# A change to a kernel

A Trainium2 kernel in raw Bass. Each change is traced through the code before it is run; then its result is given, and at the end why.

## The kernel

This version passes the check below. Parts that the changes do not touch are left out, as marked.

~~~python
import concourse.bass as bass
from concourse import mybir
from contextlib import ExitStack
FP32 = mybir.dt.float32
FP32R = mybir.dt.float32r
BF16 = mybir.dt.bfloat16
U32 = mybir.dt.uint32
ALU = mybir.AluOpType
ACT = mybir.ActivationFunctionType
AXX = mybir.AxisListType.X
P = 128
H = P // 2
BATCH, SEQ, DM = 4, 1024, 256
TOK = BATCH * SEQ
NT = TOK // P
TPB = SEQ // P
KD = DM // P
LN_EPS = 1e-5
DI, NS = 512, 16
KI = DI // P
NH, HD = 16, 16
RMS_EPS = 1.1920929e-07
class Chain:
    def __init__(self, eng, sem, per_tile):
        self.eng, self.sem, self.per, self.k, self.base = eng, sem, per_tile, 0, 0
    def at(self, t):
        assert self.k in (0, self.per), (self.k, self.per)
        self.base, self.k = t * self.per, 0
    def step(self, ins):
        ins.then_inc(self.sem, 1)
        self.k += 1
        return ins
    def wait(self):
        self.eng.wait_ge(self.sem, self.base + self.k)
    def link(self, ins):
        self.step(ins)
        self.wait()
# ... lines 38 to 42 left out
def wait(eng, sem, value):
    if not isinstance(value, int) or value > 0:
        eng.wait_ge(sem, value)
# ... lines 46 to 49 left out
def interleaved(eng, tiles, steps, unroll=2):
    lags = max(lag for lag, _ in steps)
    first = -(-(lags + 2) // unroll) * unroll
    def at(tau):
        for lag, step in steps:
            if 0 <= tau - lag < tiles:
                step(tau - lag, (tau - lag) // unroll, (tau - lag) % unroll)
# ... lines 57 to 67 left out
    c["ident"] = ident = sb("ident", [P, P])
    c["one"] = one = sb("one", [P, 1])
# ... lines 70 to 109 left out
CAP = TOK + P
G = 2
NG = NT // G
def front(nc, sb, pb, sem, c, x_in, w_in_dram, w_abc_dram, w_out_dram, norm_w_dram, x1_dram, w_gate_dram, gate_b_dram,
          gathered, kept, E, fetch):
    ident, mhalf, one, neg_one, causal4 = c["ident"], c["mhalf"], c["one"], c["neg_one"], c["causal4"]
# ... lines 116 to 119 left out
    n_list = 2 * NT + E - 1
    prob_all, tile_list = kept["prob"], kept["tiles"]
    best_all, pos_f_all, moved = kept["best_at"], kept["pos_f"], kept["moved"]
# ... lines 123 to 128 left out
    x_t = sb("x_t", [P, 3, B4, DM])
# ... lines 130 to 132 left out
    rstd = sb("rstd", [P, B4])
    xn = sb("xn", [P, B4, DM])
    xnt = sb("xnt", [P, 2, KD, P])
# ... lines 136 to 169 left out
    total = sb("total", [P, B4])
    inv = sb("inv", [P, B4])
    best = sb("best", [P, B4, 8])
    best_at = sb("best_at", [P, B4, 8], U32)
# ... lines 174 to 179 left out
    pos_f = sb("pos_f", [P, B4, 2])
    pos = sb("pos", [P, 2, B4, 2], U32)
    experts = kept["experts"]
    zeros = sb("zeros", [P, DM])
    earlier = sb("earlier", [P, P], BF16)
    all_ones = sb("all_ones", [P, P], BF16)
    region = sb("region", [P, E])
    count = sb("count", [P, E])
    count_i = sb("count_i", [P, E], U32)
    n_tiles = sb("n_tiles", [P, E])
    one_e = sb("one_e", [P, E])
    end = sb("end", [P, E])
# ... lines 192 to 198 left out
    ps_y = pb("ps_y", [P, KI, P])
# ... lines 200 to 209 left out
    w_in_loaded, w_abc_loaded, w_out_loaded, w_gate_loaded, w_steps, zeroed, set_up = (sem("p_" + n) for n in (
        "w_in_loaded", "w_abc_loaded", "w_out_loaded", "w_gate_loaded", "w_steps", "zeroed", "set_up"))
    x_loaded = [sem(f"p_x_loaded{s}") for s in range(3)]
# ... lines 213 to 229 left out
    scattered = c["moved"]["r0_scattered"]
# ... lines 231 to 238 left out
    def live(ch):
        return 0 <= ch < C
    with nc.Block() as block:
        @block.sync
        def _(sp):
            def load(ch):
                wait(sp, x1_ready, B4 * (ch - 2))
                sp.dma_start(x_t[:, ch % 3], chunk(x_in, ch)).then_inc(x_loaded[ch % 3], 16)
            def store(ch):
                sp.wait_ge(x1_ready, B4 * (ch + 1))
                sp.dma_start(chunk(x1_dram, ch), x1[:, ch % 2]).then_inc(x1_stored[ch % 2], 16)
# ... lines 250 to 283 left out
            def gate(k, b):
                n = B4 * k + b
                pool.wait_ge(gated_ready, n + 1)
                pool.wait_ge(sig_ready, 2 * n + 2)
                nc.gpsimd.tensor_tensor(xi[:, k % 2, b, :], xi[:, k % 2, b, :], sig_z[:, n % 2, :],
                                        ALU.mult).then_inc(xi_ready, 1)
# ... lines 290 to 369 left out
            def gate(k, b):
                n = B4 * k + b
                dve.wait_ge(sig_ready, 2 * n + 1)
                wait(dve, st_done, k - 1)
                nc.vector.tensor_tensor(xi[:, k % 2, b, :], ps_h[0][:], sig_a[:, n % 2, :], ALU.mult).then_inc(gated_ready, 1)
# ... lines 375 to 704 left out
        def _(pe):
# ... lines 706 to 932 left out
            pe.wait_ge(entry_ready, 2)
            for i in range(2):
# ... lines 935 to 941 stand in the diff
    blocks, w_down, b_down = down
# ... lines 943 to 953 stand in the diff
    ps_x = pb(name + "ps_x", [P, KD, P])
    ps_h = [pb(f"{name}ps_h{s}", [P, width]) for s in range(2)]
    ps_ht = [pb(f"{name}ps_ht{s}", [P, blocks, P]) for s in range(2)]
    ps_y = [pb(f"{name}ps_y{s}", [P, DM]) for s in range(2)]
    x_loaded = [sem(f"{name}x_loaded{s}") for s in range(RING)]
    stored = [sem(f"{name}stored{s}") for s in range(RING)]
    xt_done, xt_ready, h_done, sig_ready, gated, h_ready, ht_done, ht_ready, y_done, y_ready = (sem(name + n) for n in (
# ... lines 961 to 966 left out
    def live(t):
        return 0 <= t < n_list
    with nc.Block() as block:
        @block.sync
        def _(sp):
            row = {}
            def load(t):
# ... lines 974 to 982 stand in the diff
            def look_up(t):
                expert.update(enumerate(entries(pe, t, 0, E - 1), t))
            def turn_x(t):
                pe.wait_ge(x_loaded[t % RING], 16 * (t // RING) + 16)
# ... lines 987 to 990 left out
            def go_up(t):
                pe.wait_ge(xt_ready, t + 1)
                wait(pe, h_ready, t - 1)
                for j in range(KD):
                    last = nc.tensor.matmul(ps_h[t % 2][:], xt[:, t % 2, j, :], w_up[:, j, bass.ts(expert[t], width)],
                                            start=(j == 0), stop=(j == KD - 1))
                last.then_inc(h_done, 1)
# ... lines 998 to 1003 left out
            def go_down(t):
                pe.wait_ge(ht_ready, t + 1)
                wait(pe, y_ready, t - 1)
                for j in range(blocks):
                    last = nc.tensor.matmul(ps_y[t % 2][:], ht[:, t % 2, j, :], w_down[:, j, bass.ts(expert[t], DM)],
                                            start=(j == 0), stop=(j == blocks - 1))
                last.then_inc(y_done, 1)
# ... lines 1011 to 1024 left out
        def _(dve):
            expert = {}
            def hide(t):
# ... lines 1028 to 1031 left out
                if relu:
                    nc.vector.tensor_tensor(h[:, t % 2, :], ps_h[t % 2][:], b_up[:, bass.ts(expert[t], width)], ALU.add).then_inc(h_ready, 1)
                else:
                    dve.wait_ge(sig_ready, t + 1)
                    nc.vector.tensor_tensor(act_g[:, t % 2, :], ps_h[t % 2][:, 0:hidden], sig[:, t % 2, :], ALU.mult).then_inc(gated, 1)
                    dve.wait_ge(gated, t + 1)
                    nc.vector.tensor_tensor(h[:, t % 2, :], ps_h[t % 2][:, hidden:2 * hidden], act_g[:, t % 2, :], ALU.mult).then_inc(h_ready, 1)
            def finish(t):
                dve.wait_ge(y_done, t + 1)
                wait(dve, stored[t % RING], 16 * (t // RING))
                if b_down is not None:
                    nc.vector.tensor_tensor(y[:, t % RING, :], ps_y[t % 2][:], b_down[:, bass.ts(expert[t], DM)], ALU.add).then_inc(y_ready, 1)
                else:
                    nc.vector.tensor_copy(y[:, t % RING, :], ps_y[t % 2][:]).then_inc(y_ready, 1)
            dve.wait_ge(*weights)
            for i in range(n_list + 3):
                late(dve, i)
                if live(i - 1):
                    hide(i - 1)
                if live(i - 3):
                    finish(i - 3)
        @block.scalar
        def _(act):
            def copy_x(t):
                act.wait_ge(xt_done, t + 1)
                wait(act, h_done, t - 1)
                nc.scalar.activation(xt[:, t % 2], ps_x[:], ACT.Copy).then_inc(xt_ready, 1)
            def sigmoid(t):
                act.wait_ge(h_done, t + 1)
                wait(act, gated, t - 1)
                nc.scalar.activation(sig[:, t % 2, :], ps_h[t % 2][:, 0:hidden], ACT.Sigmoid).then_inc(sig_ready, 1)
            def copy_h(t):
                act.wait_ge(ht_done, t + 1)
                wait(act, y_done, t - 1)
                nc.scalar.activation(ht[:, t % 2], ps_ht[t % 2][:], ACT.Relu if relu else ACT.Copy).then_inc(ht_ready, 1)
            def store(t):
                act.wait_ge(y_ready, t + 1)
                act.dma_start(outputs[t * P:(t + 1) * P, :], y[:, t % RING, :]).then_inc(stored[t % RING], 16)
            for i in range(n_list + 4):
                if live(i):
                    copy_x(i)
                if not relu and live(i - 1):
# ... lines 1074 to 1083 stand in the diff
    TG = J * P
    groups = NT // J
    QK = 2 * DM
# ... lines 1087 to 1092 left out
    turn = sb("d_turn", [P, 2, SEQ])
    x_t = sb("d_x", [P, 2, J, DM])
    ye = sb("d_ye", [P, 2, J, 2, DM])
# ... lines 1096 to 1100 left out
    rstd = sb("d_rstd", [P, J])
    bias = sb("d_bias", [P, J])
    xn = sb("d_xn", [P, J, DM])
    xnt = sb("d_xnt", [P, KD, TG])
# ... lines 1105 to 1109 left out
    ps_xnt = pb("d_ps_xnt", [P, KD, TG])
# ... lines 1111 to 1119 left out
    x_loaded = [sem(f"d_x_loaded{s}") for s in range(2)]
    gathered = c["moved"]["d_gathered"]
# ... lines 1122 to 1126 left out
    def turned(g, n, part):
        first = part * QK + n // 2 * DM
        return qkt_dram[first:first + DM, bass.ts(g, TG)].rearrange("(h e i) t -> e h i t", e=2, i=HI)[n % 2]
    def live(g):
        return 0 <= g < groups
    with nc.Block() as block:
        @block.sync
        def _(sp):
            def load(g):
                wait(sp, x2_ready, J * (g - 1))
                sp.dma_start(x_t[:, g % 2], rows(x_dram, g)).then_inc(x_loaded[g % 2], 16)
# ... lines 1138 to 1165 left out
        def _(pool):
            def gather(g, tiles):
                wait(pool, x2_ready, J * (g - 1))
                for j in tiles:
                    for i in range(2):
                        nc.gpsimd.indirect_dma_start(
                            out=ye[:, g % 2, j, i, :], out_offset=None, in_=outputs[:, :],
                            in_offset=bass.IndirectOffsetOnAxis(ap=kept["pos"][:, J * g + j, i:i + 1], axis=0)).then_inc(gathered[g % 2], 16)
# ... lines 1174 to 1352 left out
QW = 2 * P
# ... lines 1354 to 1362 left out
def attention(nc, sb, pb, sem, c, q_first, k_first, first_loaded, qkt_dram, v_dram, heads_dram, inv_dram, fetch):
    ident = c["ident"]
    pairs = BATCH * PAIRS
    NC = TPB
    VR = HD + 1
    KS = 4 * HD
    STC = 4 * P
    area = sum((NC - kc) * P for kc in range(NC))
    NST = area // STC
# ... lines 1372 to 1387 left out
    HALF = NC // 2
# ... lines 1389 to 1397 left out
    region = {(kc, h): (max(kc, HALF * h) * P, (HALF * (h + 1) - max(kc, HALF * h)) * P)
              for kc in range(NC) for h in range(kc // HALF, 2)}
    order = [[(0, 0)], [(0, 1)], [(1, 1)], [(2, 1)], [(3, 1)], [(4, 1)], [(1, 0), (3, 0)], [(2, 0), (6, 1)], [(5, 1), (7, 1)]]
    chunks, place, diagonals = [], {}, []
# ... lines 1402 to 1431 left out
    filled, set_up = sem("t_filled"), sem("t_set_up")
    qk_loaded = [first_loaded] + [sem(f"t_qk_loaded{s}") for s in range(1, RINGQ)]
    row_loaded = [sem(f"t_row_loaded{s}") for s in range(RINGQ)]
    stored = [sem(f"t_stored{s}") for s in range(2)]
# ... lines 1436 to 1438 left out
    ring = []
# ... lines 1440 to 1450 left out
    def live(p):
        return 0 <= p < pairs
    with nc.Block() as block:
        @block.sync
        def _(sp):
            def load(p):
                wait(sp, st_done, NX * (p - RINGQ) + NX)
                load_heads(sp, p, qs[p % RINGQ], ks[p % RINGQ], qkt_dram, qk_loaded[p % RINGQ])
# ... lines 1459 to 1468 left out
            def store(p):
                sp.wait_ge(att_ready, p + 1)
                sp.dma_start(heads_dram[p], att[:, p % 2, :]).then_inc(stored[p % 2], 16)
# ... lines 1472 to 1535 left out
        def _(dve):
            nc.vector.memset(row_max[:], 0.0).then_inc(filled, 1)
            nc.vector.memset(ks[0][KS:P].bitcast(FP32), 1.0).then_inc(filled, 1)
            nc.vector.memset(ps_o[:], 0.0).then_inc(filled, 1)
            dve.wait_ge(set_up, 1)
            for p in range(pairs):
                wait(dve, maxt_done, p - 1)
                for x, (head, qc, k0, keys) in enumerate(row_pieces[p % 2]):
                    dve.wait_ge(s_done, NP * p + x + 1)
                    at = head * NC + qc
                    final = k0 + keys == (qc + 1) * P
                    if k0:
                        dve.wait_ge(piece_ready, NP * p + x - 1)
                    floor = first_max[:, p % 2, at:at + 1] if k0 else -3.0e38
                    to = (row_max if final else first_max)[:, p % 2, at:at + 1]
                    masks = later[:, STC + P - keys:] if final else later[:, 0:keys]
                    nc.vector.tensor_tensor_reduce(out=seen[:, (NP * p + x) % (RS + 1), 0:keys], in0=bank_of(p, x)[:, 0:keys], in1=masks, scale=1.0,
                                                   scalar=floor, op0=ALU.add, op1=ALU.max, accum_out=to).then_inc(piece_ready, 1)
            dve.wait_ge(sums_loaded, 16 * (BATCH - 1))
            nc.vector.reciprocal(sums, sums).then_inc(inv_ready, 1)
        @block.scalar
        def _(act):
# ... lines 1558 to 1562 left out
            def exponentials(p, i):
# ... lines 1564 to 1566 left out
                base = (i % NST) * STC
                nc.scalar.activation(probs[:, p % 2, i // NST, base:base + STC], ps_st[(NX * p + i) % RT][:], ACT.Exp,
                                     scale=HD ** -0.5).then_inc(exp_ready, 1)
# ... lines 1570 to 1586 left out
        def _(pe):
# ... lines 1588 to 1618 left out
            def average(p, r):
# ... lines 1620 to 1622 left out
                steps = [lane[r] for lane in lanes]
# ... lines 1624 to 1627 left out
                for g, (head, kc, q0, width, col) in enumerate(steps):
                    _, at, first = place[kc, q0 // STC]
# ... lines 1630 to 1640 left out
            for step in range(LAST):
# ... lines 1642 to 1651 left out
                        piece(p, x)
                if j in avg_at and live(q - 1):
# ... lines 1654 to 1659 stand in the diff
    return inv_dram[b * PAIRS:(b + 1) * PAIRS].rearrange("p w (c q) -> (p w c) q", q=P)
def back(nc, sb, pb, sem, c, E, heads_dram, inv_dram, res_dram, gathered, w_o_dram, w_gate_dram, total, xnt,
# ... lines 1662 to 1668 stand in the diff
    w_gate = sb("k_w_gate", [P, KD, E])
    sums = sb("k_sums", [P, P])
    inv = sb("k_inv", [P, P])
# ... lines 1672 to 1674 left out
    res = sb("k_res", [P, R, G, DM])
    stats = sb("k_stats", [P, G, 6])
    mean_var = sb("k_mean_var", [P, 2, G, 2])
# ... lines 1678 to 1684 stand in the diff
    both = sb("k_both", [P, G + 1, E], BF16)
    free_row = sb("k_free_row", [P, E])
    row = sb("k_row", [P, G, E])
# ... lines 1688 to 1694 stand in the diff
    count = sb("k_count", [P, E])
    count_i = sb("k_count_i", [P, E], U32)
    n_tiles = sb("k_n_tiles", [P, E])
    one_e = sb("k_one_e", [P, E])
    end = sb("k_end", [P, E])
# ... lines 1700 to 1706 left out
    ps_xnt = [pb(f"k_ps_xnt{s}", [P, KD, G * P]) for s in range(2)]
# ... lines 1708 to 1712 left out
    (w_o_loaded, w_loaded, sums_loaded, inv_ready, inv_stored, set_up, scaled_ready, wo_done, x_ready, ln_steps, var_ready,
     rstd_ready, bias_ready, xn_ready, xt_done, xt_ready, logits_done,
     logits_taken, best_ready, top_steps, both_ready, rank_done, row_ready, place_steps, pos_ready, shifted_ready,
     exp_ready, list_steps, entry_ready, list_done, list_ready, padded) = (sem("n_" + n) for n in (
        "w_o_loaded", "w_loaded", "sums_loaded", "inv_ready", "inv_stored", "set_up", "scaled_ready", "wo_done", "x_ready",
        "ln_steps", "var_ready", "rstd_ready", "bias_ready", "xn_ready", "xt_done", "xt_ready", "logits_done", "logits_taken", "best_ready", "top_steps", "both_ready", "rank_done",
        "row_ready", "place_steps", "pos_ready", "shifted_ready", "exp_ready", "list_steps", "entry_ready", "list_done",
# ... lines 1720 to 1725 stand in the diff
        @block.sync
        def _(sp):
            def load(g):
                s, batch, w = g % R, g // 4, g % 4
                if g == NG - 4:
                    sp.wait_ge(inv_stored, 16)
                wait(sp, x_ready, g - R + 1)
                pairs = slice(batch * PAIRS, (batch + 1) * PAIRS)
                for kd, part in ((0, 3 - w), (1, w)):
                    cols = slice(kd * QW, (kd + 1) * QW)
                    sp.dma_start(headst[:, s, kd, :], heads_dram[pairs, part * 32:part * 32 + HD, cols]).then_inc(x_loaded[s], 16)
                    sp.dma_start(inv_t[:, s, kd, :], inv_dram[pairs, part:part + 1, cols]
                                 .broadcast_to([PAIRS, HD, QW])).then_inc(x_loaded[s], 16)
                sp.dma_start(res[:, s], res_dram[g * G * P:(g + 1) * G * P, :].rearrange("(j p) n -> p j n", p=P)).then_inc(x_loaded[s], 16)
# ... lines 1740 to 1743 left out
            for g in range(3, NG):
                if g == 7:
# ... lines 1746 to 1752 stand in the diff
            for e0 in range(0, E, 4):
                rows = nc.values_load_multi_w_load_instructions(
                    pad_row[0:1, e0:e0 + 4], engines=[sp.engine], min_val=0, max_val=(E - 1) * CAP + TOK,
                    skip_runtime_bounds_check_because="a row is a region's start and a count of at most all tokens")[1]
                for at in rows:
                    sp.dma_start(gathered[bass.ds(at, P), :], zeros[:]).then_inc(padded, 16)
            sp.wait_ge(padded, 32 * E)
        @block.gpsimd
        def _(pool):
            for tile, value in ((zeros, 0.0), (one_e, 1.0), (earlier, 1.0), (all_ones, 1.0), (both, 0.0)):
                nc.gpsimd.memset(tile[:], value).then_inc(set_up, 1)
            for tile, step, n in ((experts, 1, E), (free_row, CAP, E), (region, CAP, E)):
                nc.gpsimd.iota(tile[:], pattern=[[step, n]], base=0, channel_multiplier=0,
# ... lines 1766 to 1772 stand in the diff
                pool.wait_ge(var_ready, g + 1)
                wait(pool, xn_ready, G * (g - 1))
                nc.gpsimd.tensor_tensor(rstd[:, g % 2], var_eps[:, g % 2], mhalf[:, 0:G], ALU.pow).then_inc(rstd_ready, 1)
# ... lines 1776 to 1785 stand in the diff
                if live(tick):
                    rsqrt(tick)
                if live(tick - 3):
                    scatter(tick - 3, 1)
            for s in range(X):
                pool.wait_ge(scattered[s], 32 * G * len(range(s, NG, X)))
        @block.vector
        def _(dve):
# ... lines 1794 to 1799 left out
            def scale(g):
# ... lines 1801 to 1841 left out
            def place(g):
# ... lines 1843 to 1849 left out
                place_chain.link(nc.vector.tensor_tensor(hot_row[:], hot[:], row[:].unsqueeze(2).broadcast_to([P, G, 2, E]), ALU.mult))
                place_chain.link(nc.vector.reduce_sum(pos_f_all[:, g * G:(g + 1) * G, :], hot_row[:], AXX))
# ... lines 1852 to 1858 stand in the diff
                    measure(tick)
                if live(tick - 2):
# ... lines 1861 to 1867 left out
                if tick == NG + 1:
                    nc.vector.tensor_tensor(soft[:], logits[:], best[:, :, 0:1].broadcast_to([P, NT, E]), ALU.subtract).then_inc(shifted_ready, 1)
# ... lines 1870 to 1876 stand in the diff
            chain.link(nc.vector.tensor_tensor(count[:], free_row[:], region[:], ALU.subtract))
            chain.link(nc.vector.tensor_scalar(count_i[:], count[:], float(P - 1), None, ALU.add))
# ... lines 1879 to 1883 left out
            chain.link(nc.vector.tensor_tensor(passed[:, 1], passed[:, 0], room[:], ALU.mult))
            chain.link(nc.vector.reduce_sum(sums_of[:], passed[:], AXX))
# ... lines 1886 to 1893 stand in the diff
        @block.scalar
        def _(act):
            for kd in range(KD):
                act.dma_start(w_o[:, kd, :], w_o_dram.rearrange("(u e) n -> u e n", e=2 * HD)[:, kd * HD:(kd + 1) * HD, :]).then_inc(w_o_loaded, 16)
            act.dma_start(w_gate[:], w_gate_dram.rearrange("(k p) n -> p k n", p=P)).then_inc(w_loaded, 16)
            def normalise(g):
                act.wait_ge(bias_ready, g + 1)
# ... lines 1901 to 1908 stand in the diff
            for g in range(NG):
                if g == 2:
                    fetch(act)
                normalise(g)
                copy_x(g)
            act.wait_ge(shifted_ready, 2)
            nc.scalar.activation(soft[:], soft[:], ACT.Exp).then_inc(exp_ready, 1)
            nc.scalar.activation(soft_best[:], soft_best[:], ACT.Exp).then_inc(exp_ready, 1)
            act.wait_ge(exp_ready, 2)
        @block.tensor
        def _(pe):
# ... lines 1920 to 1927 left out
            def turn_x(g):
                wait(pe, xt_ready, g - 1)
# ... lines 1930 to 1936 stand in the diff
                wait(pe, logits_taken, g)
                for j in range(G):
# ... lines 1939 to 1963 left out
            for i in range(2):
                last = nc.tensor.matmul(ps_list[0:1, i, :], entry[:, i:i + 1], ident[:], start=True, stop=True)
# ... lines 1966 to 1975 stand in the diff
    ht = sb("f_ht", [P, 2, FB, G * P])
# ... lines 1977 to 2069 stand in the diff
    H0, F1 = w1.shape[2], w_d.shape[1]
    flat = lambda a: a.rearrange("b t m -> (b t) m")
    def scratch(name, shape):
        return nc.dram_tensor(name, shape, FP32).ap()
# ... lines 2074 to 2084 left out
        sb = lambda n, s, d=FP32: own.enter_context(nc.sbuf_tensor(name + n, s, d))
        return {"E": E, "pos": sb("pos_all", [P, NT, 2], U32), "prob": sb("prob_all", [P, NT, 2]),
                "tiles": sb("tile_list", [1, 2, 2 * NT + E - 1], U32), "best_at": sb("best_all", [P, NT, 2]),
                "pos_f": sb("pos_f_all", [P, NT, 2]), "moved": sb("moved", [P, E]), "shift": sb("shift", [P, NT, 2]),
                "experts": sb("experts", [P, E])}
    x1_dram, x2_dram, v_dram = (scratch(n, [TOK, DM]) for n in ("x1_dram", "x2_dram", "v_dram"))
# ... lines 2091 to 2098 stand in the diff
        moe0_loaded, moe1_loaded, first_loaded = sem("moe0_loaded"), sem("moe1_loaded"), sem("t_qk_loaded0")
        ahead = ExitStack()
        x_in = flat(x)
        with ExitStack() as first:
            early = lambda n, s, d=FP32: first.enter_context(nc.sbuf_tensor(n, s, d))
            c = constants(nc, keep, early, sem)
            c["moved"] = {n: [sem(f"{n}{s}") for s in range(2)] for n in ("r0_scattered", "d_gathered", "r1_scattered", "f_gathered")}
            kept = router_keep(first, "r0_", E0)
            with ExitStack() as weights:
                wsb = lambda n, s, d=FP32: weights.enter_context(nc.sbuf_tensor(n, s, d))
# ... lines 2109 to 2118 left out
        with nc.Block() as block:
            @block.gpsimd
            def _(pool):
                pool.sem_clear(range(min(used), max(used) + 1))
        wsb = lambda n, s, d=FP32: whole.enter_context(nc.sbuf_tensor(n, s, d))
        wgu_sb = wsb("wgu_sb", [P, KD, E1 * 2 * F1])
        phase(attention, c, q_first, k_first, first_loaded, qkt_dram, v_dram, headst_dram, inv_dram,
              lambda eng: load_moe1_up(eng, moe1_loaded, wgu_sb, w_gu))
        ahead.close()
# ... lines 2128 to 2142 stand in the diff
    here, picks = kept["here"][:], kept["best_at"][:].rearrange("p t i -> p (t i)")
    if i == 5:
        steps.at(0)
        steps.step(nc.vector.tensor_tensor(here, kept["experts"][:].unsqueeze(1).broadcast_to([P, 2 * NT, E]),
                                           picks.unsqueeze(2).broadcast_to([P, 2 * NT, E]), ALU.is_equal))
    if i == 7:
        steps.wait()
        steps.step(nc.vector.tensor_tensor(here, here, kept["moved"][:].unsqueeze(1).broadcast_to([P, 2 * NT, E]), ALU.mult))
    if i == 9:
        steps.wait()
        steps.step(nc.vector.reduce_sum(kept["shift"][:].rearrange("p t i -> p (t i)"), here, AXX))
    if i == 11:
# ... lines 2155 to 2167 stand in the diff
    for j in range(KD):
        eng.dma_start(w1_sb[:, j, :].rearrange("p (e h) -> p e h", h=H0),
                     w1[:, j * P:(j + 1) * P, :].rearrange("e p h -> p e h")).then_inc(loaded, 16)
    for j in range(H0 // P):
        eng.dma_start(w2_sb[:, j, :].rearrange("p (e h) -> p e h", h=DM),
                     w2[:, j * P:(j + 1) * P, :].rearrange("e p h -> p e h")).then_inc(loaded, 16)
    for dst, src in ((b1_sb, b1), (b2_sb, b2)):
        eng.dma_start(dst[:], src.rearrange("e h -> (e h)").partition_broadcast(P)).then_inc(loaded, 16)
    return 16 * (KD + H0 // P + 2)
def load_shared(eng, weights, sg, su, sd):
    w_up, w_down, loaded = weights
    FS = sg.shape[1]
    eng.dma_start(w_up[:, :, 0:FS], sg.rearrange("(k p) n -> p k n", p=P)).then_inc(loaded, 16)
# ... lines 2181 to 2216 left out
    for i, (shape, dtype) in enumerate(_OUTS):
# ... lines 2218 to 2221 left out
~~~

## The check

Each version is built for the chip and then run in the instruction-level simulator with its race detector on. The run must end, and the outputs must be finite and agree with the reference within bounds. A version can fail by a data race, a semaphore race, a deadlock, NaN or inf, wrong values, a read of memory that it has not written, or a refusal by the build. The simulator fills memory that was never written with NaN and refuses most reads of bytes that still belong to an earlier tile. The race detector takes semaphore waits and drains, with what follows from them, as order. Queue order serves between TensorE's matmuls and transposes, except in the row-tile case below; on another engine it does not order a compute instruction's write after an earlier compute instruction's read, whatever the distance. It also counts as data races, when nothing orders them, two engines on one PSUM bank and 32-partition quadrant, reads included; two matmuls from different row tiles of one tiling mode into one bank and quadrant; and two Pool instructions in which different Q7 cores both read or both write the same 16 partitions, the cores being counted from each operand's start partition. A wait on an engine's compute instruction covers its earlier compute instructions. Most reads of SBUF or PSUM bytes last written under another tensor's name are refused, padding included.

## Change 1, to the kernel above

~~~diff
--- before.py
+++ after.py
@@ -935,7 +935,7 @@
                 last = nc.tensor.matmul(ps_list[0:1, i, :], entry[:, i:i + 1], ident[:], start=True, stop=True)
             last.then_inc(list_done, 1)
 RING = 6
-def run_experts(nc, sb, pb, sem, c, name, E, gathered, outputs, kept, up, down, weights, late):
+def run_experts(nc, sb, pb, sem, c, name, E, gathered, outputs, kept, up, down, weights, late, by_row=False):
     ident = c["ident"]
     n_list = 2 * NT + E - 1
     width, w_up, b_up = up
@@ -943,11 +943,14 @@
     hidden = blocks * P
     relu = b_up is not None
     tiles = kept["tiles"]
-    x_t = sb(name + "x_t", [P, RING, DM])
+    x_t = sb(name + "x_t", [P, RING, gathered.shape[1]])
     xt = sb(name + "xt", [P, 2, KD, P])
     h = sb(name + "h", [P, 2, hidden])
     ht = sb(name + "ht", [P, 2, blocks, P])
     y = sb(name + "y", [P, RING, DM])
+    if by_row:
+        place = sb(name + "place", [P, n_list], U32)
+        place_taken = sem(name + "place_taken")
     if not relu:
         sig = sb(name + "sig", [P, 2, hidden])
         act_g = sb(name + "act_g", [P, 2, hidden])
@@ -974,9 +977,29 @@
                 if t % 4 == 0:
                     row.update(enumerate(entries(sp, t, 1, E * CAP + (E - 1) * P), t))
                 wait(sp, xt_done, t - RING + 1)
+                if by_row:
+                    wait(sp, place_taken, t - RING + 1)
                 sp.dma_start(x_t[:, t % RING, :], gathered[bass.ds(row[t], P), :]).then_inc(x_loaded[t % RING], 16)
             for t in range(n_list):
                 load(t)
+        if by_row:
+            @block.gpsimd
+            def _(pool):
+                def take_place(t):
+                    pool.wait_ge(x_loaded[t % RING], 16 * (t // RING) + 16)
+                    nc.gpsimd.tensor_copy(place[:, t:t + 1], x_t[:, t % RING, DM:DM + 1]).then_inc(place_taken, 1)
+                def send(t):
+                    pool.wait_ge(place_taken, t + 1)
+                    pool.wait_ge(y_ready, t + 1)
+                    nc.gpsimd.indirect_dma_start(out=outputs[:, :], out_offset=bass.IndirectOffsetOnAxis(ap=place[:, t:t + 1], axis=0),
+                                                 in_=y[:, t % RING, :], in_offset=None).then_inc(stored[t % RING], 16)
+                for i in range(n_list + 3):
+                    if live(i):
+                        take_place(i)
+                    if live(i - 3):
+                        send(i - 3)
+                for s in range(RING):
+                    pool.wait_ge(stored[s], 16 * len(range(s, n_list, RING)))
         @block.tensor
         def _(pe):
             expert = {}
@@ -1074,10 +1097,11 @@
                     sigmoid(i - 1)
                 if live(i - 2):
                     copy_h(i - 2)
-                if live(i - 4):
+                if not by_row and live(i - 4):
                     store(i - 4)
-            for s in range(RING):
-                act.wait_ge(stored[s], 16 * len(range(s, n_list, RING)))
+            if not by_row:
+                for s in range(RING):
+                    act.wait_ge(stored[s], 16 * len(range(s, n_list, RING)))
 def project_qkv(nc, sb, pb, sem, c, x_dram, outputs, kept, sum_dram, w_qkv_dram, rope_dram, qkt_dram, v_dram, fetch):
     ident, mhalf = c["ident"], c["mhalf"]
     J = 4
@@ -1654,6 +1678,7 @@
                     for r in avg_at[j]:
                         average(q - 1, r)
 FS = 256
+SHARED_BACK = 0
 def sums_of_batch(heads_dram, b):
     return heads_dram[b * PAIRS:(b + 1) * PAIRS].rearrange("p (w r) (c q) -> (p w) r c q", r=32, q=P)[:, HD]
 def inverse_of_batch(inv_dram, b):
@@ -1662,7 +1687,7 @@
          kept, fetch):
     ident, mhalf = c["ident"], c["mhalf"]
     tile_list, best, soft, soft_best = kept["tiles"], kept["best"], kept["soft"], kept["soft_best"]
-    best_all, pos_f_all, moved = kept["best_at"], kept["pos_f"], kept["moved"]
+    best_all, pos_f_all = kept["best_at"], kept["pos_f"]
     n_list = 2 * NT + E - 1
     R, X = 3, 5
     w_o = sb("k_w_o", [P, KD, DM])
@@ -1678,7 +1703,8 @@
     var_eps = sb("k_var_eps", [P, 2, G])
     rstd = sb("k_rstd", [P, 2, G])
     bias = sb("k_bias", [P, 2, G])
-    xn = sb("k_xn", [P, X, G, DM])
+    xn = sb("k_xn", [P, X, G, 2, DM + 1])
+    token = sb("k_token", [P, NT, 2])
     logits = sb("k_logits", [P, NT, E])
     best_at = sb("k_best_at", [P, G, 8], U32)
     hot = sb("k_hot", [P, G, 2, E])
@@ -1688,7 +1714,7 @@
     hot_row = sb("k_hot_row", [P, G, 2, E])
     pos = sb("k_pos", [P, NT, 2], U32)
     experts = kept["experts"]
-    zeros = sb("k_zeros", [P, DM])
+    zeros = sb("k_zeros", [P, DM + 1])
     earlier = sb("k_earlier", [P, P], BF16)
     all_ones = sb("k_all_ones", [P, P], BF16)
     region = sb("k_region", [P, E])
@@ -1720,6 +1746,7 @@
         "list_ready", "padded"))
     x_loaded = [sem(f"n_x_loaded{s}") for s in range(R)]
     scattered = [sem(f"n_scattered{s}") for s in range(X)]
+    places_written, spare_written = sem("n_places_written"), sem("n_spare_written")
     def live(g):
         return 0 <= g < NG
     with nc.Block() as block:
@@ -1746,7 +1773,8 @@
                     sp.wait_ge(inv_ready, 1)
                     sp.dma_start(inverse_of_batch(inv_dram, BATCH - 1), inv[:]).then_inc(inv_stored, 16)
                 load(g)
-            sp.wait_ge(set_up, 10)
+            sp.wait_ge(set_up, 11)
+            sp.wait_ge(spare_written, 1)
             for e in range(E):
                 sp.dma_start(gathered[E * CAP + e * P:E * CAP + (e + 1) * P, :], zeros[:]).then_inc(padded, 16)
             sp.wait_ge(list_ready, 1)
@@ -1766,7 +1794,11 @@
                                allow_small_or_imprecise_dtypes=True).then_inc(set_up, 1)
             nc.gpsimd.iota(place_no[:], pattern=[[0, 1]], base=0, channel_multiplier=1,
                            allow_small_or_imprecise_dtypes=True).then_inc(set_up, 1)
-            pool.wait_ge(set_up, 9)
+            nc.gpsimd.iota(token[:], pattern=[[P, NT], [TOK, 2]], base=0, channel_multiplier=1,
+                           allow_small_or_imprecise_dtypes=True).then_inc(set_up, 1)
+            pool.wait_ge(set_up, 10)
+            nc.gpsimd.iota(zeros[:, DM:DM + 1], pattern=[[0, 1]], base=2 * TOK, channel_multiplier=1,
+                           allow_small_or_imprecise_dtypes=True).then_inc(spare_written, 1)
             nc.gpsimd.affine_select(out=earlier[:], in_=earlier[:], compare_op=ALU.is_gt, fill=0.0, base=0,
                                     pattern=[[1, P]], channel_multiplier=-1).then_inc(set_up, 1)
             def rsqrt(g):
@@ -1776,10 +1808,11 @@
             def scatter(g, j):
                 if j == 0:
                     pool.wait_ge(pos_ready, g + 1)
+                    pool.wait_ge(places_written, g + 1)
                 for i in range(2):
                     nc.gpsimd.indirect_dma_start(
                         out=gathered[:, :], out_offset=bass.IndirectOffsetOnAxis(ap=pos[:, g * G + j, i:i + 1], axis=0),
-                        in_=xn[:, g % X, j, :], in_offset=None).then_inc(scattered[g % X], 16)
+                        in_=xn[:, g % X, j, i, :], in_offset=None).then_inc(scattered[g % X], 16)
             for tick in range(NG + 3):
                 if live(tick - 3):
                     scatter(tick - 3, 0)
@@ -1852,7 +1885,7 @@
                 nc.vector.tensor_copy(pos[:, g * G:(g + 1) * G, :], pos_f_all[:, g * G:(g + 1) * G, :]).then_inc(pos_ready, 1)
             scale(0)
             scale(1)
-            dve.wait_ge(set_up, 10)
+            dve.wait_ge(set_up, 11)
             for tick in range(NG + 2):
                 if live(tick):
                     add_res(tick)
@@ -1870,7 +1903,7 @@
                     nc.vector.tensor_tensor(soft_best[:], best[:, :, 0:2], best[:, :, 0:1].broadcast_to([P, NT, 2]), ALU.subtract).then_inc(shifted_ready, 1)
                 if live(tick - 2):
                     place(tick - 2)
-            chain = Chain(dve, list_steps, 11)
+            chain = Chain(dve, list_steps, 9)
             chain.at(0)
             dve.wait_ge(row_ready, 2 * NG)
             nc.vector.tensor_copy(pad_row[:], free_row[0:1, :]).then_inc(list_ready, 1)
@@ -1886,8 +1919,6 @@
             nc.vector.tensor_scalar(entry[:, 0:1], sums_of[:, 0:1], float(E - 1), None, ALU.min).then_inc(entry_ready, 1)
             nc.vector.scalar_tensor_tensor(out=entry[:, 1:2], in0=place_no[:], scalar=float(P), in1=sums_of[:, 1:2], op0=ALU.mult,
                                            op1=ALU.add).then_inc(entry_ready, 1)
-            chain.link(nc.vector.tensor_tensor(moved[:], end[:], n_tiles[:], ALU.subtract))
-            chain.link(nc.vector.scalar_tensor_tensor(out=moved[:], in0=moved[:], scalar=float(P), in1=region[:], op0=ALU.mult, op1=ALU.subtract))
             dve.wait_ge(list_done, 1)
             nc.vector.tensor_copy(tile_list[:], ps_list[0:1, :, 0:n_list]).then_inc(list_ready, 1)
             dve.wait_ge(list_ready, 2)
@@ -1901,8 +1932,11 @@
                 if g >= X:
                     act.wait_ge(scattered[g % X], 32 * G * (g // X))
                 for j in range(G):
-                    nc.scalar.activation(xn[:, g % X, j, :], total[:, g * G + j, :], ACT.Identity, bias=bias[:, g % 2, j:j + 1],
-                                         scale=rstd[:, g % 2, j:j + 1]).then_inc(xn_ready, 1)
+                    nc.scalar.activation(xn[:, g % X, j, :, 0:DM], total[:, g * G + j, :].unsqueeze(1).broadcast_to([P, 2, DM]), ACT.Identity,
+                                         bias=bias[:, g % 2, j:j + 1], scale=rstd[:, g % 2, j:j + 1]).then_inc(xn_ready, 1)
+                if g == 0:
+                    act.wait_ge(set_up, 11)
+                nc.scalar.activation(xn[:, g % X, :, :, DM], token[:, g * G:(g + 1) * G, :], ACT.Copy).then_inc(places_written, 1)
             def copy_x(g):
                 act.wait_ge(xt_done, g + 1)
                 nc.scalar.activation(xnt[:, :, g * G * P:(g + 1) * G * P], ps_xnt[g % 2][:], ACT.Copy).then_inc(xt_ready, 1)
@@ -1930,7 +1964,7 @@
                 for j in range(G):
                     pe.wait_ge(xn_ready, G * g + j + 1)
                     for kd in range(KD):
-                        last = nc.tensor.transpose(ps_xnt[g % 2][:, kd, j * P:(j + 1) * P], xn[:, g % X, j, kd * P:(kd + 1) * P], ident[:])
+                        last = nc.tensor.transpose(ps_xnt[g % 2][:, kd, j * P:(j + 1) * P], xn[:, g % X, j, 0, kd * P:(kd + 1) * P], ident[:])
                 last.then_inc(xt_done, 1)
             def weigh(g):
                 pe.wait_ge(xt_ready, g + 1)
@@ -1966,10 +2000,9 @@
             last.then_inc(list_done, 1)
 def finish(nc, sb, pb, sem, c, outputs, kept, total, xnt, weights, out_dram):
     w_up, w_down, w_loaded = weights
-    FS = w_up.shape[2] // 2
     FB = FS // P
-    R = 3
-    ye = sb("f_ye", [P, R, G, 2, DM])
+    R = 4
+    ye = sb("f_ye", [P, R, 2, G, DM])
     y = sb("f_y", [P, 2, G, DM])
     sig = sb("f_sig", [P, 2, FB, G * P])
     act_g = sb("f_act_g", [P, 2, FB, G * P])
@@ -1977,93 +2010,111 @@
     ps_g = [pb(f"f_ps_g{s}", [P, FB, G * P]) for s in range(2)]
     ps_u = [pb(f"f_ps_u{s}", [P, FB, G * P]) for s in range(2)]
     ps_y = [pb(f"f_ps_y{s}", [P, G, DM]) for s in range(2)]
-    g_done, u_done, y_done, sig_ready, gated, h_ready, one_added, two_added, y_ready = (sem("f_" + n) for n in (
-        "g_done", "u_done", "y_done", "sig_ready", "gated", "h_ready", "one_added", "two_added", "y_ready"))
-    gathered = [sem(f"f_came{s}") for s in range(R)]
+    g_done, u_done, y_done, sig_ready, gated, h_ready, one_added, two_added, summed = (sem("f_" + n) for n in (
+        "g_done", "u_done", "y_done", "sig_ready", "gated", "h_ready", "one_added", "two_added", "summed"))
+    loaded = [sem(f"f_loaded{s}") for s in range(R)]
     stored = [sem(f"f_stored{s}") for s in range(2)]
-    def live(g):
-        return 0 <= g < NG
+    NS = NG - SHARED_BACK
+    order = []
+    for k in range(NS + 1):
+        order += [k] if k < SHARED_BACK else []
+        order += [SHARED_BACK + k - 1] if k else []
+    turn = {g: q for q, g in enumerate(order)}
+    def live(k):
+        return 0 <= k < NS
     with nc.Block() as block:
-        @block.gpsimd
-        def _(pool):
-            for g in range(NG):
-                wait(pool, two_added, G * (g - R + 1))
-                for j in range(G):
-                    for i in range(2):
-                        nc.gpsimd.indirect_dma_start(
-                            out=ye[:, g % R, j, i, :], out_offset=None, in_=outputs[:, :],
-                            in_offset=bass.IndirectOffsetOnAxis(ap=kept["pos"][:, g * G + j, i:i + 1], axis=0)).then_inc(gathered[g % R], 16)
         @block.vector
         def _(dve):
-            def gate(g):
-                dve.wait_ge(sig_ready, g + 1)
-                nc.vector.tensor_tensor(act_g[:, g % 2], ps_g[g % 2][:], sig[:, g % 2], ALU.mult).then_inc(gated, 1)
-                dve.wait_ge(gated, g + 1)
-                dve.wait_ge(u_done, g + 1)
-                wait(dve, y_done, g - 1)
-                nc.vector.tensor_tensor(ht[:, g % 2], ps_u[g % 2][:], act_g[:, g % 2], ALU.mult).then_inc(h_ready, 1)
-            def combine(g):
-                dve.wait_ge(gathered[g % R], 32 * G * (g // R) + 32 * G)
+            def gate(k):
+                dve.wait_ge(sig_ready, k + 1)
+                nc.vector.tensor_tensor(act_g[:, k % 2], ps_g[k % 2][:], sig[:, k % 2], ALU.mult).then_inc(gated, 1)
+                dve.wait_ge(gated, k + 1)
+                dve.wait_ge(u_done, k + 1)
+                wait(dve, y_done, k - 1)
+                nc.vector.tensor_tensor(ht[:, k % 2], ps_u[k % 2][:], act_g[:, k % 2], ALU.mult).then_inc(h_ready, 1)
+            def add_up(g):
+                q = turn[g]
+                shared = g >= SHARED_BACK
+                dve.wait_ge(loaded[q % R], 32 * (q // R) + 32)
                 for j in range(G):
                     t = g * G + j
-                    nc.vector.scalar_tensor_tensor(out=total[:, t, :], in0=ye[:, g % R, j, 0, :], scalar=kept["prob"][:, t, 0:1],
+                    nc.vector.scalar_tensor_tensor(out=total[:, t, :], in0=ye[:, q % R, 0, j, :], scalar=kept["prob"][:, t, 0:1],
                                                    in1=total[:, t, :], op0=ALU.mult, op1=ALU.add).then_inc(one_added, 1)
+                wait(dve, stored[q % 2], 16 * (q // 2))
                 for j in range(G):
                     t = g * G + j
-                    dve.wait_ge(one_added, t + 1)
-                    nc.vector.scalar_tensor_tensor(out=total[:, t, :], in0=ye[:, g % R, j, 1, :], scalar=kept["prob"][:, t, 1:2],
-                                                   in1=total[:, t, :], op0=ALU.mult, op1=ALU.add).then_inc(two_added, 1)
-                dve.wait_ge(two_added, G * g + G)
-                dve.wait_ge(y_done, g + 1)
-                wait(dve, stored[g % 2], 16 * (g // 2))
-                nc.vector.tensor_tensor(y[:, g % 2], total[:, g * G:(g + 1) * G, :], ps_y[g % 2][:], ALU.add).then_inc(y_ready, 1)
-            for tick in range(NG + 1):
-                if live(tick):
-                    gate(tick)
-                if live(tick - 1):
-                    combine(tick - 1)
+                    dve.wait_ge(one_added, G * q + j + 1)
+                    nc.vector.scalar_tensor_tensor(out=total[:, t, :] if shared else y[:, q % 2, j, :], in0=ye[:, q % R, 1, j, :],
+                                                   scalar=kept["prob"][:, t, 1:2], in1=total[:, t, :], op0=ALU.mult, op1=ALU.add).then_inc(two_added, 1)
+                if shared:
+                    k = g - SHARED_BACK
+                    dve.wait_ge(two_added, G * q + G)
+                    dve.wait_ge(y_done, k + 1)
+                    nc.vector.tensor_tensor(y[:, q % 2], total[:, g * G:(g + 1) * G, :], ps_y[k % 2][:], ALU.add).then_inc(summed, 1)
+            for k in range(NS + 1):
+                if live(k):
+                    gate(k)
+                if k < SHARED_BACK:
+                    add_up(k)
+                if live(k - 1):
+                    add_up(SHARED_BACK + k - 1)
         @block.scalar
         def _(act):
-            for g in range(NG):
-                act.wait_ge(g_done, g + 1)
-                wait(act, gated, g - 1)
-                nc.scalar.activation(sig[:, g % 2], ps_g[g % 2][:], ACT.Sigmoid).then_inc(sig_ready, 1)
+            for k in range(NS):
+                act.wait_ge(g_done, k + 1)
+                wait(act, gated, k - 1)
+                nc.scalar.activation(sig[:, k % 2], ps_g[k % 2][:], ACT.Sigmoid).then_inc(sig_ready, 1)
         @block.sync
         def _(sp):
-            for g in range(NG):
-                sp.wait_ge(y_ready, g + 1)
-                sp.dma_start(out_dram[g * G * P:(g + 1) * G * P, :].rearrange("(j p) n -> p j n", p=P), y[:, g % 2]).then_inc(stored[g % 2], 16)
+            def load(q):
+                wait(sp, two_added, G * (q - R + 1))
+                for i in range(2):
+                    first = i * TOK + order[q] * G * P
+                    sp.dma_start(ye[:, q % R, i], outputs[first:first + G * P, :].rearrange("(j p) n -> p j n", p=P)).then_inc(loaded[q % R], 16)
+            def store(q):
+                g = order[q]
+                sp.wait_ge(two_added, G * q + G)
+                if g >= SHARED_BACK:
+                    sp.wait_ge(summed, g - SHARED_BACK + 1)
+                sp.dma_start(out_dram[g * G * P:(g + 1) * G * P, :].rearrange("(j p) n -> p j n", p=P), y[:, q % 2]).then_inc(stored[q % 2], 16)
+            for q in range(R):
+                load(q)
+            for q in range(NG):
+                if q + R < NG:
+                    load(q + R)
+                store(q)
             for s in range(2):
                 sp.wait_ge(stored[s], 16 * (NG // 2))
         @block.tensor
         def _(pe):
-            def go_up(g):
+            def go_up(k):
+                cols = slice((SHARED_BACK + k) * G * P, (SHARED_BACK + k + 1) * G * P)
                 for f in range(FB):
                     for kd in range(KD):
-                        last = nc.tensor.matmul(ps_g[g % 2][:, f, :], w_up[:, kd, f * P:(f + 1) * P],
-                                                xnt[:, kd, g * G * P:(g + 1) * G * P], start=(kd == 0), stop=(kd == KD - 1))
+                        last = nc.tensor.matmul(ps_g[k % 2][:, f, :], w_up[:, kd, f * P:(f + 1) * P],
+                                                xnt[:, kd, cols], start=(kd == 0), stop=(kd == KD - 1))
                 last.then_inc(g_done, 1)
-                wait(pe, h_ready, g - 1)
+                wait(pe, h_ready, k - 1)
                 for f in range(FB):
                     for kd in range(KD):
-                        last = nc.tensor.matmul(ps_u[g % 2][:, f, :], w_up[:, kd, FS + f * P:FS + (f + 1) * P],
-                                                xnt[:, kd, g * G * P:(g + 1) * G * P], start=(kd == 0), stop=(kd == KD - 1))
+                        last = nc.tensor.matmul(ps_u[k % 2][:, f, :], w_up[:, kd, FS + f * P:FS + (f + 1) * P],
+                                                xnt[:, kd, cols], start=(kd == 0), stop=(kd == KD - 1))
                 last.then_inc(u_done, 1)
-            def go_down(g):
-                pe.wait_ge(h_ready, g + 1)
-                wait(pe, y_ready, g - 1)
+            def go_down(k):
+                pe.wait_ge(h_ready, k + 1)
+                wait(pe, summed, k - 1)
                 for j in range(G):
                     for f in range(FB):
-                        last = nc.tensor.matmul(ps_y[g % 2][:, j, :], ht[:, g % 2, f, j * P:(j + 1) * P], w_down[:, f, :],
+                        last = nc.tensor.matmul(ps_y[k % 2][:, j, :], ht[:, k % 2, f, j * P:(j + 1) * P], w_down[:, f, :],
                                                 start=(f == 0), stop=(f == FB - 1))
                 last.then_inc(y_done, 1)
             pe.wait_ge(w_loaded, 48)
-            for tick in range(NG + 1):
-                if live(tick):
-                    wait(pe, gated, tick - 1)
-                    go_up(tick)
-                if live(tick - 1):
-                    go_down(tick - 1)
+            for k in range(NS + 1):
+                if live(k):
+                    wait(pe, gated, k - 1)
+                    go_up(k)
+                if live(k - 1):
+                    go_down(k - 1)
 def build(nc, x, w_in, w_abc, w_out, norm_w, gate_w, gate_b, w1, b1, w2, b2, w_qkv, w_o, rope, w_route, w_gu, w_d,
           sg, su, sd, out):
     E0, E1 = gate_w.shape[1], w_route.shape[1]
@@ -2091,8 +2142,8 @@
     headst_dram = scratch("headst_dram", [BATCH * PAIRS, P, 2 * QW])
     inv_dram = scratch("inv_dram", [BATCH * PAIRS, 4, 2 * QW])
     qkt_dram = scratch("qkt_dram", [4 * DM, TOK])
-    gathered = [scratch(f"gathered{i}_dram", [E * (CAP + P), DM]) for i, E in enumerate((E0, E1))]
-    outputs = [scratch(f"outputs{i}_dram", [(2 * NT + E - 1) * P, DM]) for i, E in enumerate((E0, E1))]
+    gathered = [scratch("gathered0_dram", [E0 * (CAP + P), DM]), scratch("gathered1_dram", [E1 * (CAP + P), DM + 1])]
+    outputs = [scratch("outputs0_dram", [(2 * NT + E0 - 1) * P, DM]), scratch("outputs1_dram", [2 * TOK + P, DM])]
     with ExitStack() as whole:
         keep = lambda n, s, d=FP32: whole.enter_context(nc.sbuf_tensor(n, s, d))
         sem = lambda n: whole.enter_context(nc.semaphore(n))
@@ -2128,15 +2179,14 @@
         wd_sb = wsb("wd_sb", [P, F1 // P, E1 * DM])
         kept = router_keep(whole, "r1_", E1)
         kept.update(best=wsb("r1_best", [P, NT, 8]), soft=wsb("r1_soft", [P, NT, E1]), soft_best=wsb("r1_soft_best", [P, NT, 2]),
-                    sum=wsb("r1_soft_sum", [P, NT]), inv=wsb("r1_soft_inv", [P, NT]), here=wsb("r1_here", [P, 2 * NT, E1]),
-                    steps=Chain(nc.vector, sem("r1_settled"), 8))
+                    sum=wsb("r1_soft_sum", [P, NT]), inv=wsb("r1_soft_inv", [P, NT]), steps=Chain(nc.vector, sem("r1_settled"), 3))
         total = wsb("whole_sum", [P, NT, DM])
         xnt_all = wsb("xnt_all", [P, KD, TOK])
         shared = wsb("w_shared_up", [P, KD, 2 * sg.shape[1]]), wsb("w_shared_down", [P, sg.shape[1] // P, DM]), sem("shared_loaded")
         phase(back, c, E1, headst_dram, inv_dram, x2_dram, gathered[1], w_o, w_route, total, xnt_all, kept,
               lambda eng: (load_moe1_down(eng, moe1_loaded, wd_sb, w_d), load_shared(eng, shared, sg, su, sd)))
         phase(run_experts, c, "m1_", E1, gathered[1], outputs[1], kept, (2 * F1, wgu_sb, None), (F1 // P, wd_sb, None),
-              (moe1_loaded, 16 * (KD + 1)), lambda dve, i: settle(dve, nc, kept, i))
+              (moe1_loaded, 16 * (KD + 1)), lambda dve, i: weights_of_choice(dve, nc, kept, i), by_row=True)
         phase(finish, c, outputs[1], kept, total, xnt_all, shared, flat(out))
 def settle(dve, nc, kept, i):
     steps, E = kept["steps"], kept["E"]
@@ -2155,13 +2205,18 @@
         steps.wait()
         steps.link(nc.vector.tensor_tensor(kept["shift"][:], kept["shift"][:], kept["pos_f"][:], ALU.add))
         steps.step(nc.vector.tensor_copy(kept["pos"][:], kept["shift"][:]))
-    if i == 13 and "soft" in kept:
+    if i == 13:
+        steps.wait()
+def weights_of_choice(dve, nc, kept, i):
+    steps = kept["steps"]
+    if i == 5:
+        steps.at(0)
         steps.step(nc.vector.reduce_sum(kept["sum"][:], kept["soft"][:], AXX))
-    if i == 15 and "soft" in kept:
+    if i == 7:
         steps.wait()
         steps.link(nc.vector.reciprocal(kept["inv"][:], kept["sum"][:]))
         steps.step(nc.vector.tensor_tensor(kept["prob"][:], kept["soft_best"][:], kept["inv"][:].unsqueeze(2).broadcast_to([P, NT, 2]), ALU.mult))
-    if i == 17:
+    if i == 9:
         steps.wait()
 def load_moe0(eng, loaded, w1_sb, w1, w2_sb, w2, b1_sb, b1, b2_sb, b2):
     H0 = w1.shape[2]
~~~

### Trace

1. The hunks, in order.
- `run_experts`: `by_row` flag; `x_t` row width follows `gathered.shape[1]`; new `place` [P, n_list] U32 and semaphore `place_taken`.
- `run_experts` sync/gpsimd: `load` gains a wait; a Pool block takes the place column and scatters `y` into `outputs`. The scalar engine's store and tail waits become conditional.
- Module: `SHARED_BACK = 0`.
- `back`: `moved` is dropped; `xn` becomes [P, 5, 2, 2, 257]; `token` [P, 32, 2]; `zeros` is 257 wide; semaphores `places_written`, `spare_written`.
- `back` sync, Pool, vector: `set_up` counts go 10→11 and 9→10; two iotas are added; the scatter takes copy `i`; the chain goes 11→9.
- `back` scalar, PE: activation into two copies, a Copy of `token`, transposes of copy 0.
- `finish`: gathers become plain loads; ring 4; `order`, `turn`, `summed`.
- `build`: `gathered1` 257 wide, `outputs1` [8320, 256]; `here` leaves r1's set; Chain 3; `settle` is split.

2. Setup counts in `back`. Pool performs five memsets, three iotas in the loop, then `place_no`: 9. `token` makes 10, and `pool.wait_ge(set_up, 10)` matches. `affine_select` makes 11, and the sync and vector waits are 11. Could the column iota into `zeros` race with its memset? The wait for 10 stands between them, and it covers different Q7 cores as well. The sync queue reads `zeros` after `spare_written` 1. Any `set_up` wait in the omitted PE lines cannot be checked. PE use of `earlier` in ranking would naturally follow `both_ready`, from the vector engine after its wait for 11, but those lines are left out.

3. Values. `token[p,t,i] = p + 128t + 4096i`, from 0 to 8191; the spare column is `8192 + p`, at most 8319. All are exact in fp32, and `outputs1` has 8192 + 128 = 8320 rows. No index is out of bounds.

4. `xn` writes. For g=0: output [P,2,256] at slot 0, j, columns 0:256; input `total` row with a step-0 middle dim; bias and scale are [P,1]. The place Copy writes [P,2,2] at column 256. Both are fp32 SBUF patterns on ScalarE, with partitions in dim 0 and 4-byte alignment. `act.wait_ge(set_up, 11)` at g=0 covers `token` for all later g. Can it deadlock? Pool reaches 11 without needing ScalarE, so no.

5. Scatter order. `scatter(g,0)` waits for `pos_ready` g+1 and `places_written` g+1. The latter is a ScalarE instruction issued after both normalising activations of g, so it covers copies 0 and 1 too. Reuse at g=5: ScalarE waits for `scattered[0]` ≥ 32·2·1 = 64, and four DMAs of 16 make 64. At g=15 the wait is 192, which is three uses. The PE reads of g−5 ended before `xt_done`, which `copy_x` waited for. `xn_ready` still rises by 2 per g, so `rsqrt` and `turn_x` keep their counts.

6. Padding. `gathered[E*CAP + e*P ...]` and the `rows` pads are [128,257] on both sides. A `rows` pad starts at most at (E−1)·CAP+4096 and ends at up to E·CAP. Every padded row therefore carries a place 8192+q.

7. Chain. The two removed links wrote only `moved`, whose reader `settle` no longer runs for r1. `at` is called once, so 9 raises no assertion. `weights_of_choice`: step (1), wait, link (2), step (3), wait; this agrees with Chain 3. For r0, `settle` makes 1+1+1+2 = 5 steps and now waits at i==13, inside `n_list + 3`. `pos` is settled before the phase ends.

8. Expert pipeline. `take_place(t)` waits for `x_loaded[t%6]` ≥ 16(t//6)+16. Trip t=6: `load(6)` waits for `xt_done` 1 and `place_taken` 1, so slot 0 has been read by both PE and Pool, and the semaphore cannot advance under either wait. `tensor_copy` fp32→U32 on Pool is SBUF to SBUF. `send(t)` waits for `place_taken` t+1 and `y_ready` t+1, so offsets and data are ready. `finish(6)` waits for `stored[0]` ≥ 16, which `send(0)` gives. Pool at i=9 does `take_place(9)`, then `send(6)`; `load(9)` needs `place_taken` 4, already met at i=3. No cycle. The last trip has i = n_list+2, sending tile n_list−1, and the tail waits equal the uses per slot.

9. Do two sends write the same DRAM bytes? Token places are unique. Padding places are not: each expert's tail tile and every surplus tile writes rows from 8192 up. Within one DMA the rows 8192+q are distinct, so the Trainium skill's rule about unique scatter indices holds. Across DMAs, `send(t+1)` waits only for `place_taken` t+2 and `y_ready` t+2, and `finish(t+1)` waits for the store six tiles earlier. Adjacent surplus tiles thus write the same spare rows with no completion wait. The Trainium skill's DMA page says that a shared queue does not order completed writes. This is a real unordered write pair. No one reads the rows: `finish` loads end at row i·4096 + 16·256 ≤ 8192, so values cannot suffer. Whether it is flagged depends on how the detector treats the rows of an indirect write. The unchanged scatters into `gathered[:, :]` are mutually unordered too and yet pass, so they are not taken as whole-tensor writes; exact rows or no check both remain possible. This stays open.

10. `finish`. `NS` = 16, and `order` is 0..15 because the first append is always empty. `loaded[q%4]`: two DMAs per use, waited at 32(q//4)+32. `load(4)` waits for `two_added` 2, after position 0's reads. q=15: `load` needs `two_added` 24, reached after position 11. `store(q)` waits for `two_added` 2q+2 and `summed` q+1. `y[q%2]` is written after `stored[q%2]` ≥ 16(q//2). `one_added` G·q+j+1 guards the read of `total`; `two_added` guards the sum. `ps_y[k%2]` is reused after `summed` k−1, which covers k−2. Row i·4096 + 256g + 128j + p matches `token` and `prob[p,t,i]`. Every row below 8192 is written by one of the choices before the phase boundary.

11. The shared width now comes from module `FS = 256`. With two column blocks `ps_g` is [P,2,256], exactly 2 KiB. Agreement with `sg.shape[1]` rests on the input shape, which is not printed.

12. Space. `xn` grows from 10240 to 20560 bytes, `ye` in `finish` from 12288 to 16384, `token` adds 256, and `here` gives back 256·E1. The full total cannot be formed because tensor shapes and omitted allocations are missing.

13. Weighing. Every count, slot and index that is printed closes. The riskiest access is the scatter into the spare rows: overlapping and unordered, but never read. The normal rows are safe through unique `token` values and `pool.wait_ge(place_taken, t + 1)`. The overlap is the leading fault candidate, a data race if indirect rows are compared exactly; space is second. With values and order of all consumed data sound, a pass is somewhat likelier.

Verdict before the run: it passes the check (chance of passing: 62 in 100).

### Result

The version failed with a data race.

~~~text
RaceCondition: Single-core race (core 0)
WRITE(outputs1_dram) without proper synchronization with prior op WRITE(outputs1_dram) that updates m1_stored3 to 32, but this WRITE only waited on m1_stored3 >= 16 since its last clear or decrement (8 increments before that are not counted). Both are SDMA packets (numbered per (queue, engine) ring, over the whole run, in the order their producers registered them): prior is packet #201 on SWDGE queue 0 (qPoolDynamic) engine 6; current is packet #205 on SWDGE queue 0 (qPoolDynamic) engine 0: different SDMA engines of one queue, and nothing but a waited semaphore orders packets across engines. R [cut]
Prior Instruction I-25029 :  PL DMACopy out=[dt.float32@outputs1_dram_set:[[256, 8320], [1, 256]]] in=[dt.float32@m1_y_set+768:[[1536, 128], [1, 256]], dt.uint32@m1_place_set+9:[[79, 128], [1, 1]], R[Pool_last_index_25027]] queue=qPoolDynamic mode=Copy oob_is_err=True cce_op=AluOpType.bypass single_packet=False ant_dge_precooked=False  update:S[m1_stored3]+=16
Current Instruction I-25057 :  PL DMACopy out=[dt.float32@outputs1_dram_set:[[256, 8320], [1, 256]]] in=[dt.float32@m1_y_set+256:[[1536, 128], [1, 256]], dt.uint32@m1_place_set+13:[[79, 128], [1, 1]], R[Pool_last_index_25055]] queue=qPoolDynamic mode=Copy oob_is_err=True cce_op=AluOpType.bypass single_packet=False ant_dge_precooked=False  update:S[m1_stored1]+=16
~~~

## Trying a fix

Step 9 found it. Slot 3 at 32 with column 9 is `send(9)`; column 13 in slot 1 is `send(13)`. Both are likely experts' tail tiles sharing spare rows. `send` must wait for the preceding scatter's completion, which chains every pair; the message is cut.

~~~diff
--- before.py
+++ after.py
@@ -991,4 +991,5 @@
                 def send(t):
                     pool.wait_ge(place_taken, t + 1)
+                    wait(pool, stored[(t - 1) % RING], 16 * ((t - 1) // RING) + 16)
                     pool.wait_ge(y_ready, t + 1)
                     nc.gpsimd.indirect_dma_start(out=outputs[:, :], out_offset=bass.IndirectOffsetOnAxis(ap=place[:, t:t + 1], axis=0),
~~~

Each scatter now starts only after its predecessor's full 16, so no two writes of `outputs1_dram` overlap in time. At t=0 the value is 0 and `wait` skips it; `send(13)` waits for `stored[0]` at 48. A slot's next increment is issued by Pool after that wait, so no semaphore race, and an issued store needs nothing later, so no deadlock. No space is added. A fault in `finish`, hidden by this stop, remains the main risk. Chance of passing: 88 in 100.

The patched version passed the check.

The pass bears out that unordered scatters were the fault, and no second one showed in `finish`. That both tiles are tails stays a guess at left-out lines. The patch cures the race with more order than needed: tiles with disjoint rows wait too, so the overlap of up to six scatters is given up. Spare rows of each tile's own would keep it. The patched version was not run on a chip.

## Why change 1 failed

One queue does not order packets across DMA engines, as the message says and the Trainium skill's DMA page agrees, and here no wait or drain orders the two writes to one row. The check exempts no row for being unread. Before the change, `store` wrote `outputs[t * P:(t + 1) * P, :]`, disjoint for each tile, so no order was needed. On a chip the collision would do no harm: `finish` loads only rows below 8192. The checker alone objects.

The trace in hindsight. Step 9 found the kind of pair, then left it open: "exact rows or no check both remain possible". Step 13 then forecast a pass because the rows are never read. The check's text takes semaphore waits and drains as order and makes no exception for memory that nobody reads, so the race was the reading to prefer.



"Adjacent surplus tiles" was too narrow. The wait behind `send(13)` reaches tile 7, so tiles 8 to 12 may all be in flight; the reported pair is four apart. The patched version's wait on the tile before removes all of these overlaps, not only the adjacent ones.

Step 12's list of growth omits `place` (316 bytes with the printed stride 79), 24 bytes of `x_t` and 4 of `zeros`, without effect here.

To carry over. When a change scatters padding through an index column, check that the dummy rows differ between all DMAs that can be in flight together, or that a semaphore wait orders those DMAs; under this check an unordered double write fails even if nobody reads the row.
